# A change to a kernel

A Trainium2 kernel in raw Bass. Each change is traced through the code before it is run; then its result is given, and at the end why.

## The inputs

From the reference program:

~~~python
kernel_name = 'mk_vit_tower_d1_tok_img768_r4_bc7ff5'
~~~

The reference program's inputs, by name, type and shape:

~~~text
x: float32 [32, 3, 96, 96]
L0_tok_W: float32 [192, 768]
L0_tok_b: float32 [192]
L0_tok_ln_w: float32 [192]
L0_tok_ln_b: float32 [192]
L0_attn_ln_gamma: float32 [192]
L0_attn_ln_beta: float32 [192]
L0_attn_w_qkv: float32 [2304, 192]
L0_attn_w_out: float32 [192, 768]
L0_attn_b_out: float32 [192]
L0_ffn_wr: float32 [16, 192]
L0_ffn_w1: float32 [16, 768, 192]
L0_ffn_b1: float32 [16, 768]
L0_ffn_w2: float32 [16, 192, 768]
L0_ffn_b2: float32 [16, 192]
~~~

## The kernel

This version passes the check below. Parts that the changes do not touch are left out, as marked.

~~~python
from contextlib import ExitStack
import concourse.bass as bass
# ... lines 3 to 8 stand in the diff
ACT = mybir.ActivationFunctionType
AX = mybir.AxisListType
P = 128
IMAGES = 32
IMAGE = 36
TOKENS = IMAGES * IMAGE
PER_GROUP = 3
GROUP = PER_GROUP * IMAGE
GROUPS = -(-TOKENS // GROUP)
LAST = TOKENS - (GROUPS - 1) * GROUP
D = 192
DB = D - P
KB = DB + 1
PATCH = 768
PK = PATCH // P
HEADS = 12
DH = 64
INNER = HEADS * DH
UNITS = 3
UH = HEADS // UNITS
EXPERTS = 16
F = 768
FK = F // P
TOPK = 2
EPS = 1e-5
MASKED = -1e30
WINDOW = 256
WT = WINDOW // P
ROUNDS = -(-TOKENS // WINDOW)
QS = ROUNDS * WT
ROW = EXPERTS * QS
SLOTS = P * ROW
PAIRS = TOPK * TOKENS
FILLS = 5
LOOPED = 2
FIRST_LOOPED = 3
class Group:
    def __init__(self, at, i=None):
        self.no = at if i is None else i * 2 + at
        self.par = at % 2
        self.half = at // 2 if i is None else i + at // 2
        self.live = i is not None or 0 <= at < GROUPS
        self.n = LAST if i is None and at == GROUPS - 1 else GROUP
def due(count):
    return not isinstance(count, int) or count > 0
def held(eng, count):
    return count if isinstance(count, int) else eng.to_reg(count)
def pipeline(eng, iteration):
    for at in range(-2, FIRST_LOOPED):
        iteration(at, None)
    with eng.Fori(0, LOOPED) as i:
        iteration(FIRST_LOOPED, i)
        iteration(FIRST_LOOPED + 1, i)
# ... lines 62 to 69 stand in the diff
        def sb(name, shape, dt=F32):
            return ctx.enter_context(nc.sbuf_tensor(name, shape, dt))
        def bank(name, *dims):
            return ctx.enter_context(nc.psum_tensor(name, [P, *(dims or (512,))], F32))
# ... lines 74 to 81 stand in the diff
        tokb = sb("tokb", [P, D])
# ... lines 83 to 92 stand in the diff
        mask_r = sb("mask_r", [P, 2, GROUP], BF16)
        minus_half = sb("minus_half", [P, 1])
# ... lines 95 to 97 left out
        patch = sb("patch", [P, 2, PK * GROUP])
        lin = sb("lin", [P, D])
# ... lines 100 to 112 stand in the diff
        prob = sb("prob", [P, 2, UH, GROUP])
        prob_t = sb("prob_t", [P, 2, UH, GROUP])
        rsum = sb("rsum", [P, UH])
        cx = sb("cx", [P, 2, UH, DH])
# ... lines 117 to 122 stand in the diff
        gates_all = sb("gates_all", [P, GROUPS, TOPK])
# ... lines 124 to 143 left out
        rounds = sb("rounds", [1, 1], I32)
# ... lines 145 to 158 stand in the diff
        part = sb("part", [P, GROUPS, D])
        result = sb("result", [P, GROUPS, D])
        tok_ps = bank("tok_ps")
        turn_ps = bank("turn_ps")
        fill_ps = [bank("fill0_ps"), bank("fill1_ps")]
# ... lines 164 to 171 stand in the diff
        pads_made, pads_out = sem("pads_made"), sem("pads_out")
        zeroed = sem("zeroed")
        embed_done, xc_turned, fill_done = sem("embed_done"), sem("xc_turned"), sem("fill_done")
        score_done, prob_turned, av_done = sem("score_done"), sem("prob_turned"), sem("av_done")
# ... lines 176 to 184 stand in the diff
        max_ready, diff_ready, rsum_ready, ctx_ready = (
            sem(s) for s in ("max_ready", "diff_ready", "rsum_ready", "ctx_ready"))
        h2_ready, st4_ready, mv4_ready, z_ready = (
            sem(s) for s in ("h2_ready", "st4_ready", "mv4_ready", "z_ready"))
        top_ready, top_i_ready, top_e_ready, ldiff_ready = (
            sem(s) for s in ("top_ready", "top_i_ready", "top_e_ready", "ldiff_ready"))
        lsum_ready, lrec_ready, gates_ready = sem("lsum_ready"), sem("lrec_ready"), sem("gates_ready")
        onehot_ready, chosen_ready, seen_ready = sem("onehot_ready"), sem("chosen_ready"), sem("seen_ready")
        rank_ready, rank_i_ready, block_ready, slot_f_ready, slot_ready = (
            sem(s) for s in ("rank_ready", "rank_i_ready", "block_ready", "slot_f_ready", "slot_ready"))
        most_ready, most_i_ready, rounds_ready = sem("most_ready"), sem("most_i_ready"), sem("rounds_ready")
        halved, rows_ready = sem("halved"), sem("rows_ready")
        xt_ready, y_ready = sem("xt_ready"), sem("y_ready")
        part_ready, result_ready = sem("part_ready"), sem("result_ready")
# ... lines 199 to 215 stand in the diff
        TO0 = 1
        def unit_of(g, u):
            return UNITS * g.no + u, (g.par + u) % 2
        def scores_view(n):
            return score_ps[0:n, :, 0:2 * GROUP].rearrange("p e (j s) -> p e j s", j=2)[:, :, :, 0:n]
# ... lines 221 to 224 left out
        def _(sp):
            def load_patches(a):
                count = held(sp, a.no - 1)
                sp.wait_ge(begun, 1)
                if due(count):
                    sp.wait_ge(embed_done, count)
                dst = patch[:, a.par, 0:PK * a.n]
                src = patches_last if a.n == LAST else patches[bass.ds(a.no, 1)].rearrange("a p n -> (a p) n")
# ... lines 233 to 270 stand in the diff
                sp.wait_ge(slots_out[buf], 16 * TOPK * ((GROUPS + 1 - buf) // 2))
            sp.dma_start(table[:, :], slot_table.rearrange("(p s) a -> p (s a)", p=P)).then_inc(table_in, 16)
            sp.wait_ge(rounds_ready, 1)
            with sp.Fori(0, sp.value_load(rounds[0:1, 0:1], min_val=1, max_val=ROUNDS)) as r:
# ... lines 275 to 277 left out
                for buf in range(2):
# ... lines 279 to 288 stand in the diff
            sp.dma_start(y_back[0:LAST, G1, :], rows[G1 * GROUP:, :]).then_inc(y_in, 16)
            sp.wait_ge(result_ready, GROUPS)
            sp.dma_start(out[0:G1 * GROUP, :].rearrange("(g t) n -> t g n", g=G1), result[0:GROUP, 0:G1, :]).then_inc(all_out, 16)
            sp.dma_start(out[G1 * GROUP:, :], result[0:LAST, G1, :]).then_inc(all_out, 16)
            sp.wait_ge(all_out, 32)
# ... lines 294 to 315 stand in the diff
                               base=IMAGE - 1, pattern=[[0, 2], [-1, GROUP]], channel_multiplier=IMAGE).then_inc(const, 1)
            pool.iota(pads[:, :], pattern=[[1, ROW]], base=PAIRS, channel_multiplier=ROW).then_inc(pads_made, 1)
            pool.iota(pairs[:, :, :], pattern=[[TOPK * GROUP, GROUPS], [1, TOPK]], base=0,
                      channel_multiplier=TOPK).then_inc(pads_made, 1)
# ... lines 320 to 324 left out
            def iteration(at, i):
                d, a = Group(at - 1, i), Group(at + 2, i)
                if d.live:
                    count, count_free = held(pool, d.no + 1), held(pool, d.no)
# ... lines 329 to 333 left out
                if a.live:
                    count, count_free = held(pool, a.no + 1), held(pool, a.no)
                    pool.wait_ge(begun, 1)
                    pool.wait_ge(mv1_ready, count)
                    if due(count_free):
                        pool.wait_ge(h_ready, count_free)
                    rsqrt(a.n, mv1, 1.0, EPS, ve1, ve1_ready, rs1, rs1_ready, a.no)
                    count, count_free = held(pool, a.no + 1), held(pool, a.no)
# ... lines 342 to 355 stand in the diff
                        pool.wait_ge(slots_out[d.par], d.half * (16 * TOPK))
                    pool.tensor_copy(pair[0:d.n, d.par, :],
                                     pairs[0:d.n, bass.ds(d.no, 1), :].rearrange("p a n -> p (a n)")).then_inc(pair_ready, 1)
                    count, count_free = held(pool, d.no + 1), held(pool, d.no + 1)
                    pool.wait_ge(begun, 1)
                    pool.wait_ge(pair_ready, count)
# ... lines 362 to 364 left out
                    for k in range(TOPK):
                        pool.indirect_dma_start(
                            slot_table, bass.IndirectOffsetOnAxis(ap=slot[0:d.n, d.par, k:k + 1], axis=0),
                            pair[0:d.n, d.par, k:k + 1], None).then_inc(slots_out[d.par], 16)
            pipeline(pool, iteration)
            def gather(buf, col, n):
                pool.tensor_copy(from_row[:, buf, :], table_z[:, bass.ds(col, WT)]).then_inc(from_ready, 1)
                count = held(pool, n + 1)
                pool.wait_ge(begun, 1)
# ... lines 374 to 380 stand in the diff
            for buf in range(2):
                pool.wait_ge(z_out[buf], 16 * ((GROUPS + 1 - buf) // 2))
            gather(0, 0, 0)
            gather(1, QS, 1)
            pool.tensor_copy(to_row[:, 0, :], table[:, 0:WT]).then_inc(to_ready, 1)
            pool.wait_ge(rounds_ready, 1)
            with pool.Fori(0, pool.value_load(rounds[0:1, 0:1], min_val=1, max_val=ROUNDS)) as r:
                def pair_of_experts(j, last):
                    half = r * (EXPERTS // 2) + j
                    for buf in range(2):
# ... lines 391 to 394 left out
                        count, count_y = held(pool, n + (1 + TO0)), held(pool, n + (1 + Y0))
# ... lines 396 to 410 left out
            for buf in range(2):
                pool.wait_ge(zg_in[buf], halves * (16 * WT) + 16 * WT)
        @block.scalar
        def _(act):
            def turn_xn(a):
# ... lines 416 to 425 stand in the diff
                if f < UNITS:
                    if due(b.no * UNITS + (f + 1 - 2 * UNITS)):
                        act.wait_ge(score_done, b.no * UNITS + (f + 1 - 2 * UNITS))
                    act.activation(qk[:, b.par, f, :, 0:b.n],
                                   ps[:, 0:UH * GROUP].rearrange("p (c t) -> p c t", c=UH)[:, :, 0:b.n],
                                   ACT.Copy).then_inc(fill_read, 1)
                else:
                    half = HEADS // 2
# ... lines 434 to 438 left out
            def exp(g, u):
                no, buf = unit_of(g, u)
                act.wait_ge(diff_ready, no + 1)
                act.activation(prob[0:g.n, buf, :, 0:g.n], prob[0:g.n, buf, :, 0:g.n], ACT.Exp,
                               scale=DH ** -0.5).then_inc(exp_ready, 1)
# ... lines 444 to 470 left out
            def iteration(at, i):
# ... lines 472 to 499 left out
                if b.live:
# ... lines 501 to 528 stand in the diff
            def embed_stats(a):
                dve.wait_ge(embed_done, a.no + 1)
                dve.tensor_tensor(lin[0:a.n, :], tok_ps[0:a.n, 0:D], tokb[0:a.n, :], ALU.add).then_inc(lin_ready, 1)
                dve.wait_ge(lin_ready, a.no + 1)
                dve.bn_stats(st1[0:a.n, :], lin[0:a.n, :]).then_inc(st1_ready, 1)
                count = held(dve, a.no + 1)
# ... lines 535 to 537 left out
            def embed_norm(a):
# ... lines 539 to 548 left out
                dve.bn_stats(st2[0:a.n, :], h[0:a.n, a.par, :]).then_inc(st2_ready, 1)
                count = held(dve, a.no + 1)
                dve.wait_ge(begun, 1)
                dve.wait_ge(st2_ready, count)
                dve.bn_aggr(mv2[0:a.n, :], st2[0:a.n, :]).then_inc(mv2_ready, 1)
# ... lines 554 to 563 stand in the diff
                dve.tensor_reduce(nmax[0:g.n, buf, :].rearrange("p (e j) -> p e j", e=2), scores_view(g.n), AX.X, ALU.max,
                                  negate=True).then_inc(max_ready, 1)
                dve.wait_ge(max_ready, no + 1)
                if due(no - 1):
# ... lines 568 to 582 left out
            def residual(d):
# ... lines 584 to 592 left out
                count = held(dve, d.no + 1)
                dve.wait_ge(begun, 1)
                dve.wait_ge(st4_ready, count)
                dve.bn_aggr(mv4[0:d.n, :], st4[0:d.n, :]).then_inc(mv4_ready, 1)
            def norm_z(d):
                dve.wait_ge(mv4_ready, d.no + 1)
# ... lines 599 to 606 stand in the diff
                n, logits = d.n, turn_ps[0:d.n, 256:256 + EXPERTS]
                count = held(dve, d.no + 1)
                dve.wait_ge(begun, 1)
                dve.wait_ge(logits_done, count)
                dve.max(top[0:n, :], logits).then_inc(top_ready, 1)
                count = held(dve, d.no + 1)
# ... lines 613 to 667 left out
            def iteration(at, i):
# ... lines 669 to 687 left out
                if d.live:
# ... lines 689 to 694 stand in the diff
                    slots(d)
                if g.live:
# ... lines 697 to 707 stand in the diff
            dve.wait_ge(most_ready, 1)
            dve.tensor_scalar(most_i[:, :], most[:, :], float(WINDOW - 1), None, ALU.add).then_inc(most_i_ready, 1)
# ... lines 710 to 714 left out
            dve.tensor_scalar(table_z[:, :], table_h[:, :], float(TOKENS - 1), None, ALU.min).then_inc(rows_ready, 1)
            def turned(buf, steps, before_last=0):
# ... lines 717 to 724 stand in the diff
            with dve.Fori(0, dve.value_load(rounds[0:1, 0:1], min_val=1, max_val=ROUNDS)) as r:
# ... lines 726 to 731 stand in the diff
                        dve.tensor_tensor(y[:, buf, :, :],
                                          score_ps[:, buf, 0:WT * D].rearrange("p (t n) -> p t n", t=WT),
                                          b2all[:, bass.ds(j * 2 + buf, 1), :].to_broadcast([P, WT, D]),
                                          ALU.add).then_inc(y_ready, 1)
# ... lines 736 to 745 left out
        def _(pe):
            def embed(a):
                pe.wait_ge(patch_in[a.par], a.half * 16 + 16)
                if due(a.no - 2):
                    pe.wait_ge(h2_ready, a.no - 2)
                if due(a.no):
                    pe.wait_ge(lin_ready, a.no)
                for k in range(PK):
# ... lines 754 to 786 stand in the diff
                pe.wait_ge(fill_read, g.no * FILLS + (u + 1))
                if due(no):
                    pe.wait_ge(diff_ready, no)
                for e in range(2):
                    pe.matmul(score_ps[0:g.n, e, 0:2 * GROUP], mask_l[:, 0:g.n],
                              mask_r[:, :, :].rearrange("p j s -> p (j s)"), start=True, stop=False,
                              skip_group_check=True)
                for e in range(2):
                    for j in range(2):
                        rows = slice(DH * e, DH * e + DH)
                        mm = pe.matmul(score_ps[0:g.n, e, j * GROUP:j * GROUP + g.n], qk[rows, g.par, u, j, 0:g.n],
                                       qk[rows, g.par, u, 2 + j, 0:g.n], start=False, stop=True, skip_group_check=True)
                mm.then_inc(score_done, 1)
            def turn_prob(g, u):
# ... lines 801 to 804 left out
                for c in range(UH):
                    mm = pe.transpose(prob_ps[0:g.n, c * GROUP:c * GROUP + g.n], prob[0:g.n, buf, c, 0:g.n],
                                      ident[0:g.n, 0:g.n])
                mm.then_inc(prob_turned, 1)
            def attend(g, u):
# ... lines 810 to 814 left out
                for c in range(UH):
                    e, j = divmod(c, 2)
                    at = 2 * j + e
                    mm = pe.matmul(ctx_ps[0:g.n, at * (DH + 1):(at + 1) * (DH + 1)], prob_t[0:g.n, buf, c, 0:g.n],
                                   v[0:g.n, g.par, UH * u + at, :], start=True, stop=True)
                mm.then_inc(av_done, 1)
            def turn_ctx(g, u):
                no, buf = unit_of(g, u)
                pe.wait_ge(ctx_ready, no + 1)
                for j in range(2):
                    at = UH * (DH + 1) + j * GROUP
                    mm = pe.transpose(ctx_ps[:, at:at + g.n],
# ... lines 827 to 829 left out
            def project(g):
# ... lines 831 to 834 left out
                for k in range(PK):
                    mm = pe.matmul(tok_ps[0:g.n, 0:D], cx_t[:, g.par, k, 0:g.n], wo[:, k, :],
# ... lines 837 to 849 left out
            def ranks(d):
# ... lines 851 to 855 left out
                o = turn_ps[0:d.n, 288:288 + EXPERTS]
                pe.matmul(o, before[0:d.n, 0:d.n], chosen[0:d.n, d.par, :], start=True, stop=False)
# ... lines 858 to 863 stand in the diff
                    fill(b, 0)
# ... lines 865 to 895 left out
                if b.live:
                    fill(b, 4)
                if g.live:
# ... lines 899 to 907 stand in the diff
            pe.matmul(tok_ps[0:1, 256:256 + EXPERTS], ones[:, 0:1], seen[:, 1 - final.par, :],
                      start=True, stop=True).then_inc(count_done, 1)
            def turn_tokens(buf, half, n):
                pe.wait_ge(zg_in[buf], half * (16 * WT) + 16 * WT)
# ... lines 912 to 919 stand in the diff
            pe.sem_inc(y_done, Y0)
            pe.wait_ge(rounds_ready, 1)
            with pe.Fori(0, pe.value_load(rounds[0:1, 0:1], min_val=1, max_val=ROUNDS)) as r:
                with pe.Fori(0, EXPERTS // 2) as j:
                    for buf in range(2):
# ... lines 925 to 950 stand in the diff
    import concourse.bacc as bacc
    from concourse.bass_utils import run_bass_kernel_spmd
# ... lines 953 to 958 stand in the diff
        "patches": feats[:, :, :G1 * GROUP].reshape(PK, P, G1, GROUP).transpose(2, 1, 0, 3).reshape(G1, P, -1),
        "patches_last": feats[:, :, G1 * GROUP:].transpose(1, 0, 2).reshape(P, -1),
# ... lines 961 to 971 stand in the diff
    given, args = {}, []
    for name in INPUTS:
        a = np.ascontiguousarray(arrays[name])
        given[f"in_{name}"] = a
        args.append(nc.dram_tensor(f"in_{name}", a.shape, mybir.dt.from_np(a.dtype), kind="ExternalInput").ap())
# ... lines 977 to 980 left out
~~~

## The check

Each version is built for the chip and then run in the instruction-level simulator with its race detector on. The run must end, and the outputs must be finite and agree with the reference within bounds. A version can fail by a data race, a semaphore race, a deadlock, NaN or inf, wrong values, a read of memory that it has not written, or a refusal by the build. The simulator fills memory that was never written with NaN and refuses most reads of bytes that still belong to an earlier tile.

## Change 1, to the kernel above

~~~diff
--- before.py
+++ after.py
@@ -3,6 +3,7 @@
 from concourse import mybir
 F32 = mybir.dt.float32
 BF16 = mybir.dt.bfloat16
+F16 = mybir.dt.float16
 I32 = mybir.dt.int32
 U32 = mybir.dt.uint32
 ALU = mybir.AluOpType
@@ -62,8 +63,8 @@
     for at in range(FIRST_LOOPED + 2 * LOOPED, GROUPS + 1):
         iteration(at, None)
 def vit_block(nc, patches, patches_last, tok_w, tok_b, tok_ln_w, tok_ln_b, gamma, beta, w_qkv, w_out, b_out,
-              w_router, w1, b1, w2, b2, out):
-    z_rows = nc.dram_tensor("z_rows", [TOKENS, D], F32, kind="Internal").ap()
+              w_router, w1, w2, b2, out):
+    z_rows = nc.dram_tensor("z_rows", [TOKENS, 2 * D], F16, kind="Internal").ap()
     slot_table = nc.dram_tensor("slot_table", [SLOTS, 1], I32, kind="Internal").ap()
     y_rows = nc.dram_tensor("y_rows", [PAIRS + SLOTS, D], F32, kind="Internal").ap()
     with ExitStack() as ctx:
@@ -74,8 +75,8 @@
         def sem(name):
             return ctx.enter_context(nc.semaphore(name))
         tokw = sb("tokw", [P, PK, D])
-        wqkv_a = sb("wqkv_a", [P, 3 * INNER])
-        wqkv_b = sb("wqkv_b", [P, 3 * INNER])
+        stage = sb("stage", [P, 2, 3 * INNER])
+        wqkv = sb("wqkv", [P, 2, 2, 3 * INNER], F16)
         wo = sb("wo", [P, PK, D])
         wr_a = sb("wr_a", [P, EXPERTS])
         wr_b = sb("wr_b", [P, EXPERTS])
@@ -83,10 +84,11 @@
         lnw = sb("lnw", [P, D])
         lnb = sb("lnb", [P, D])
         bo = sb("bo", [P, D])
-        gb_a = sb("gb_a", [P, 2])
-        gb_b = sb("gb_b", [P, 2])
+        gam = sb("gam", [P, D])
+        bet = sb("bet", [P, D])
         b2all = sb("b2all", [P, EXPERTS, D])
         ident = sb("ident", [P, P])
+        ident16 = sb("ident16", [P, P], F16)
         before = sb("before", [P, P], BF16)
         ones = sb("ones", [P, P], BF16)
         mask_l = sb("mask_l", [P, GROUP], BF16)
@@ -100,13 +102,14 @@
         lnc = sb("lnc", [P, D])
         h = sb("h", [P, 2, D])
         xc = sb("xc", [P, D])
+        xf = sb("xf", [P, D])
+        xs = sb("xs", [P, 2, D], F16)
         st1, st2, st4 = (sb(f"st{k}", [P, 6]) for k in (1, 2, 4))
         mv1, mv2, mv4 = (sb(f"mv{k}", [P, 2]) for k in (1, 2, 4))
         ve1, ve2, ve4 = (sb(f"ve{k}", [P, 1]) for k in (1, 2, 4))
         rs1, rs2, rs4 = (sb(f"rs{k}", [P, 1]) for k in (1, 2, 4))
         hb_all = sb("hb_all", [P, GROUPS, D])
-        xn_a = sb("xn_a", [P, 2, GROUP])
-        xn_b = sb("xn_b", [P, 2, GROUP])
+        xn = sb("xn", [P, 2, 3, GROUP], F16)
         qk = sb("qk", [P, 2, UNITS, UH, GROUP])
         v = sb("v", [P, 2, HEADS, DH + 1])
         nmax = sb("nmax", [P, 2, UH])
@@ -117,6 +120,7 @@
         cx_t = sb("cx_t", [P, 2, PK, GROUP])
         h2 = sb("h2", [P, 2, D])
         z = sb("z", [P, 2, D])
+        zs = sb("zs", [P, 2, 2, D], F16)
         zt_a = sb("zt_a", [P, GROUP])
         zt_b = sb("zt_b", [P, GROUP])
         base_all = sb("base_all", [P, GROUPS, D])
@@ -145,14 +149,12 @@
         table = sb("table", [P, ROW], I32)
         table_h = sb("table_h", [P, ROW], I32)
         table_z = sb("table_z", [P, ROW], I32)
-        w1_a = sb("w1_a", [P, 2, F])
-        w1_b = sb("w1_b", [P, 2, F])
-        w2_s = sb("w2_s", [P, 2, FK, D])
+        w1_s = sb("w1_s", [P, 2, 2, 2, F], F16)
+        w2_s = sb("w2_s", [P, 2, FK * D + FK])
         from_row = sb("from_row", [P, 2, WT], I32)
         to_row = sb("to_row", [P, 2, WT], I32)
-        zg = sb("zg", [P, 2, WT, D])
-        xt_a = sb("xt_a", [P, 2, WINDOW])
-        xt_b = sb("xt_b", [P, 2, WINDOW])
+        zg = sb("zg", [P, 2, WT, 2, D], F16)
+        xt = sb("xt", [P, 2, 3, WINDOW], F16)
         hid = sb("hid", [P, 2, FK, WINDOW])
         y = sb("y", [P, 2, WT, D])
         y_back = sb("y_back", [P, GROUPS, TOPK * D])
@@ -164,8 +166,11 @@
         score_ps = bank("score_ps", 2, 512)
         prob_ps = bank("prob_ps")
         ctx_ps = bank("ctx_ps")
+        turn16_ps = turn_ps[:, :].bitcast(F16)
+        w1_stage = stage[:, :, 0:2 * F]
         hid_ps = [fill_ps[0], fill_ps[1], prob_ps]
         tokw_in, rows_in, qkv_in, wo_in = sem("tokw_in"), sem("rows_in"), sem("qkv_in"), sem("wo_in")
+        b2_in = sem("b2_in")
         patch_in = [sem("patch_in0"), sem("patch_in1")]
         begun = sem("begun")
         const = sem("const")
@@ -176,9 +181,12 @@
         ctx_turned, proj_done, z_turned = sem("ctx_turned"), sem("proj_done"), sem("z_turned")
         logits_done, rank_done, count_done = sem("logits_done"), sem("rank_done"), sem("count_done")
         hid_done, zg_turned, y_done = sem("hid_done"), sem("zg_turned"), sem("y_done")
+        qkv_high, w1_high = sem("qkv_high"), sem("w1_high")
         xn_ready, fill_read, exp_ready = sem("xn_ready"), sem("fill_read"), sem("exp_ready")
         prob_t_ready, ctx_t_ready, zt_ready = sem("prob_t_ready"), sem("ctx_t_ready"), sem("zt_ready")
         lexp_ready, gelu_ready = sem("lexp_ready"), sem("gelu_ready")
+        qkv_low, w1_low = sem("qkv_low"), sem("w1_low")
+        xf_ready, xs_high, xs_ready = sem("xf_ready"), sem("xs_high"), sem("xs_ready")
         lin_ready, st1_ready, mv1_ready, lnc_ready, h_ready = (
             sem(s) for s in ("lin_ready", "st1_ready", "mv1_ready", "lnc_ready", "h_ready"))
         st2_ready, mv2_ready, xc_ready = sem("st2_ready"), sem("mv2_ready"), sem("xc_ready")
@@ -199,17 +207,18 @@
         ve1_ready, rs1_ready, ve2_ready, rs2_ready, ve4_ready, rs4_ready = (
             sem(s) for s in ("ve1_ready", "rs1_ready", "ve2_ready", "rs2_ready", "ve4_ready", "rs4_ready"))
         hb_ready, base_ready, pair_ready = sem("hb_ready"), sem("base_ready"), sem("pair_ready")
+        zs_high, zs_ready = sem("zs_high"), sem("zs_ready")
         from_ready, to_ready = sem("from_ready"), sem("to_ready")
         z_out = [sem("z_out0"), sem("z_out1")]
         slots_out = [sem("slots_out0"), sem("slots_out1")]
         table_in = sem("table_in")
-        w_in = [sem("w_in0"), sem("w_in1")]
+        w1_in = [sem("w1_in0"), sem("w1_in1")]
+        w2_in = [sem("w2_in0"), sem("w2_in1")]
         zg_in = [sem("zg_in0"), sem("zg_in1")]
         y_out = [sem("y_out0"), sem("y_out1")]
         y_in = sem("y_in")
         all_out = sem("all_out")
-        W_DMAS = 4
-        CONSTS = 6
+        CONSTS = 7
         Y0 = 2
         GELU0 = 3
         HID0 = 1
@@ -233,38 +242,36 @@
                 sp.dma_start(dst, src).then_inc(patch_in[a.par], 16)
             sp.dma_start(tokw[:, :, :], tok_w.rearrange("p (k n) -> p k n", k=PK)).then_inc(tokw_in, 16)
             load_patches(Group(0))
-            for tile, row in ((tokb, tok_b), (lnw, tok_ln_w), (lnb, tok_ln_b), (bo, b_out)):
+            for tile, row in ((tokb, tok_b), (lnw, tok_ln_w), (lnb, tok_ln_b), (gam, gamma), (bet, beta),
+                              (bo, b_out)):
                 sp.dma_start(tile[:, :], row.rearrange("(a n) -> a n", a=1).to_broadcast([P, D])).then_inc(rows_in, 16)
-            for c, col in enumerate((gamma, beta)):
-                column = col.rearrange("(n a) -> n a", a=1)
-                sp.dma_start(gb_a[:, c:c + 1], column[0:P, :]).then_inc(rows_in, 16)
-                sp.dma_start(gb_b[0:DB, c:c + 1], column[P:D, :]).then_inc(rows_in, 16)
             load_patches(Group(1))
-            sp.dma_start(wqkv_a[:, :], w_qkv[0:P, :]).then_inc(qkv_in, 16)
-            sp.dma_start(wqkv_b[0:DB, :], w_qkv[P:D, :]).then_inc(qkv_in, 16)
+            sp.dma_start(stage[:, :, :], w_qkv.rearrange("p (c n) -> p c n", c=2)).then_inc(qkv_in, 16)
             sp.dma_start(wo[:, :, :], w_out.rearrange("p (k n) -> p k n", k=PK)).then_inc(wo_in, 16)
             sp.dma_start(wr_a[:, :], w_router[0:P, :]).then_inc(wo_in, 16)
             sp.dma_start(wr_b[0:DB, :], w_router[P:D, :]).then_inc(wo_in, 16)
             sp.wait_ge(pads_made, 1)
             sp.dma_start(slot_table.rearrange("(p s) a -> p (s a)", p=P), pads[:, :]).then_inc(pads_out, 16)
             sp.dma_start(b2all[:, :, :], b2.rearrange("e n -> (e n)").rearrange("(a n) -> a n", a=1)
-                         .to_broadcast([P, EXPERTS * D]).rearrange("p (e n) -> p e n", e=EXPERTS)).then_inc(rows_in, 16)
+                         .to_broadcast([P, EXPERTS * D]).rearrange("p (e n) -> p e n", e=EXPERTS)).then_inc(b2_in, 16)
             def iteration(at, i):
                 d, a = Group(at - 1, i), Group(at + 2, i)
                 if a.live and at >= 0:
                     load_patches(a)
                 if d.live:
-                    sp.wait_ge(z_ready, d.no + 1)
-                    sp.dma_start(z_rows[bass.ds(d.no * GROUP, d.n), :], z[0:d.n, d.par, :]).then_inc(z_out[d.par], 16)
+                    sp.wait_ge(zs_ready, d.no + 1)
+                    sp.dma_start(z_rows[bass.ds(d.no * GROUP, d.n), :],
+                                 zs[0:d.n, d.par, :, :].rearrange("p c n -> p (c n)")).then_inc(z_out[d.par], 16)
             pipeline(sp, iteration)
             def load_expert(buf, e, n):
+                one = bass.ds(e, 1)
+                if not isinstance(n, int):
+                    sp.wait_ge(w1_low, n - 1)
+                sp.dma_start(w1_stage[:, buf, :], w1[one].rearrange("a p n -> (a p) n")).then_inc(w1_in[buf], 16)
                 if not isinstance(n, int):
                     sp.wait_ge(y_done, n - 1 + Y0)
-                one = bass.ds(e, 1)
-                sp.dma_start(w1_a[:, buf, :], w1[one, 0:P, :].rearrange("a p n -> (a p) n")).then_inc(w_in[buf], 16)
-                sp.dma_start(w1_b[0:DB, buf, :], w1[one, P:D, :].rearrange("a p n -> (a p) n")).then_inc(w_in[buf], 16)
-                sp.dma_start(w1_b[DB:KB, buf, :], b1[one, :]).then_inc(w_in[buf], 16)
-                sp.dma_start(w2_s[:, buf, :, :], w2[one].rearrange("a p (k n) -> (a p) k n", k=FK)).then_inc(w_in[buf], 16)
+                sp.dma_start(w2_s[:, buf, :], w2[one].rearrange("a p n -> (a p) n")).then_inc(w2_in[buf], 16)
+            sp.wait_ge(qkv_low, 2)
             load_expert(0, 0, 0)
             load_expert(1, 1, 1)
             for buf in range(2):
@@ -279,10 +286,11 @@
                     load_expert(buf, buf, r * EXPERTS + (EXPERTS + buf))
             steps = sp.value_load(rounds[0:1, 0:1], min_val=1, max_val=ROUNDS) * (EXPERTS // 2)
             for buf in range(2):
-                count, count_free = held(sp, steps * (16 * W_DMAS) + 16 * W_DMAS), held(sp, steps * (16 * WT))
+                count, count_y = held(sp, steps * 16 + 16), held(sp, steps * (16 * WT))
                 sp.wait_ge(begun, 1)
-                sp.wait_ge(w_in[buf], count)
-                sp.wait_ge(y_out[buf], count_free)
+                sp.wait_ge(w1_in[buf], count)
+                sp.wait_ge(w2_in[buf], count)
+                sp.wait_ge(y_out[buf], count_y)
             G1 = GROUPS - 1
             rows = y_rows[0:PAIRS, :].rearrange("(t k) n -> t (k n)", k=TOPK)
             sp.dma_start(y_back[0:GROUP, 0:G1, :], rows[0:G1 * GROUP, :].rearrange("(g t) n -> t g n", g=G1)).then_inc(y_in, 16)
@@ -294,22 +302,24 @@
         @block.gpsimd
         def _(pool):
             pool.memset(ident[:, :], 0.0).then_inc(begun, 1)
+            pool.memset(ident16[:, :], 0.0).then_inc(zeroed, 1)
             pool.memset(before[:, :], 1.0).then_inc(zeroed, 1)
             pool.memset(mask_l[:, :], 1.0).then_inc(zeroed, 1)
             pool.memset(mask_r[:, :, :], 0.0).then_inc(zeroed, 1)
             pool.memset(ones[:, :], 1.0).then_inc(const, 1)
             pool.memset(minus_half[:, :], -0.5).then_inc(const, 1)
             pool.wait_ge(begun, 1)
-            pool.wait_ge(zeroed, 3)
-            pool.affine_select(out=ident[:, :], in_=ident[:, :], compare_op=ALU.not_equal, fill=1.0,
-                               base=0, pattern=[[-1, P]], channel_multiplier=1).then_inc(const, 1)
+            pool.wait_ge(zeroed, 4)
+            for tile in (ident, ident16):
+                pool.affine_select(out=tile[:, :], in_=tile[:, :], compare_op=ALU.not_equal, fill=1.0,
+                                   base=0, pattern=[[-1, P]], channel_multiplier=1).then_inc(const, 1)
             pool.affine_select(out=before[:, :], in_=before[:, :], compare_op=ALU.is_gt, fill=0.0,
                                base=0, pattern=[[1, P]], channel_multiplier=-1).then_inc(const, 1)
             pool.affine_select(out=mask_l[:, :], in_=mask_l[:, :], compare_op=ALU.is_ge, fill=0.0,
                                base=0, pattern=[[1, GROUP]], channel_multiplier=-IMAGE).then_inc(zeroed, 1)
             pool.affine_select(out=mask_r[:, :, :], in_=mask_r[:, :, :], compare_op=ALU.is_ge, fill=MASKED,
                                base=0, pattern=[[0, 2], [1, GROUP]], channel_multiplier=-IMAGE).then_inc(zeroed, 1)
-            pool.wait_ge(zeroed, 5)
+            pool.wait_ge(zeroed, 6)
             pool.affine_select(out=mask_l[:, :], in_=mask_l[:, :], compare_op=ALU.is_ge, fill=0.0,
                                base=IMAGE - 1, pattern=[[-1, GROUP]], channel_multiplier=IMAGE).then_inc(const, 1)
             pool.affine_select(out=mask_r[:, :, :], in_=mask_r[:, :, :], compare_op=ALU.is_ge, fill=MASKED,
@@ -342,14 +352,20 @@
                     pool.wait_ge(begun, 1)
                     pool.wait_ge(mv2_ready, count)
                     if due(count_free):
-                        pool.wait_ge(xc_ready, count_free)
+                        pool.wait_ge(xf_ready, count_free)
                     rsqrt(a.n, mv2, 1.0 + EPS, EPS * EPS, ve2, ve2_ready, rs2, rs2_ready, a.no)
                     if at == -2:
-                        pool.wait_ge(rows_in, 16 * 9)
+                        pool.wait_ge(rows_in, 16 * 6)
                     pool.tensor_tensor(hb_all[0:a.n, bass.ds(a.no, 1), :].rearrange("p a n -> p (a n)"),
                                        h[0:a.n, a.par, :], bo[0:a.n, :], ALU.add).then_inc(hb_ready, 1)
                 if d.live:
                     pool.wait_ge(z_ready, d.no + 1)
+                    if due(d.half * 16):
+                        pool.wait_ge(z_out[d.par], d.half * 16)
+                    pool.tensor_copy(zs[0:d.n, d.par, 0, :], z[0:d.n, d.par, :]).then_inc(zs_high, 1)
+                    pool.wait_ge(zs_high, d.no + 1)
+                    pool.tensor_tensor(zs[0:d.n, d.par, 1, :], z[0:d.n, d.par, :], zs[0:d.n, d.par, 0, :],
+                                       ALU.subtract).then_inc(zs_ready, 1)
                     pool.tensor_tensor(base_all[0:d.n, bass.ds(d.no, 1), :].rearrange("p a n -> p (a n)"),
                                        h2[0:d.n, d.par, :], z[0:d.n, d.par, :], ALU.add).then_inc(base_ready, 1)
                     if due(d.half * (16 * TOPK)):
@@ -374,7 +390,7 @@
                 pool.wait_ge(from_ready, count)
                 for t in range(WT):
                     pool.indirect_dma_start(
-                        zg[:, buf, t, :], None, z_rows,
+                        zg[:, buf, t, :, :].rearrange("p c n -> p (c n)"), None, z_rows,
                         bass.IndirectOffsetOnAxis(ap=from_row[:, buf, t:t + 1], axis=0)).then_inc(zg_in[buf], 16)
             pool.sem_inc(to_ready, TO0)
             pool.wait_ge(rows_ready, 1)
@@ -416,10 +432,9 @@
                 act.wait_ge(xc_turned, a.no + 1)
                 if due(a.no * FILLS - FILLS):
                     act.wait_ge(fill_done, a.no * FILLS - FILLS)
-                act.activation(xn_a[:, a.par, 0:a.n], turn_ps[:, 0:a.n], ACT.Identity,
-                               bias=gb_a[:, 1:2], scale=gb_a[:, 0:1])
-                act.activation(xn_b[0:DB, a.par, 0:a.n], turn_ps[0:DB, P:P + a.n], ACT.Identity,
-                               bias=gb_b[0:DB, 1:2], scale=gb_b[0:DB, 0:1]).then_inc(xn_ready, 1)
+                act.activation(xn[:, a.par, :, 0:a.n],
+                               turn16_ps[:, 0:3 * GROUP].rearrange("p (c t) -> p c t", c=3)[:, :, 0:a.n],
+                               ACT.Copy).then_inc(xn_ready, 1)
             def read_fill(b, f):
                 ps = fill_ps[(b.par + f) % 2]
                 act.wait_ge(fill_done, b.no * FILLS + (f + 1))
@@ -501,28 +516,39 @@
                     read_fill(b, 4)
                 if g.live:
                     turn_ctx(g, 2)
-            act.wait_ge(rows_in, 16 * 9)
+            act.wait_ge(qkv_in, 16)
+            for c in range(2):
+                act.activation(wqkv[:, 0, c, :], stage[:, c, :], ACT.Copy).then_inc(qkv_high, 1)
             pipeline(act, iteration)
+            def high(buf, c, half):
+                act.wait_ge(w1_in[buf], half * 16 + 16)
+                return act.activation(w1_s[:, buf, 0, c, :], w1_stage[:, buf, c * F:(c + 1) * F], ACT.Copy)
+            for c in range(2):
+                high(0, c, 0).then_inc(w1_high, 1)
             act.sem_inc(gelu_ready, GELU0)
             act.wait_ge(rounds_ready, 1)
             with act.Fori(0, act.value_load(rounds[0:1, 0:1], min_val=1, max_val=ROUNDS)) as r:
                 with act.Fori(0, EXPERTS // 2) as j:
                     for buf in range(2):
                         n = r * EXPERTS + j * 2 + buf
+                        half = r * (EXPERTS // 2) + j
                         act.wait_ge(y_done, n - 1 + Y0)
+                        act.wait_ge(w2_in[buf], half * 16 + 16)
                         for c in range(FK // 2):
+                            if c < 2:
+                                if c == 0:
+                                    act.wait_ge(hid_done, n * 3 + HID0)
+                                high(1 - buf, c, half + buf).then_inc(w1_high, 1)
                             act.wait_ge(hid_done, n * 3 + (c + 1 + HID0))
-                            act.activation(hid[:, buf, 2 * c:2 * c + 2, :],
-                                           hid_ps[c][:, :].rearrange("p (k t) -> p k t", k=2),
-                                           ACT.Gelu).then_inc(gelu_ready, 1)
+                            for k in (2 * c, 2 * c + 1):
+                                op = act.activation(hid[:, buf, k, :],
+                                                    hid_ps[c][:, (k % 2) * WINDOW:(k % 2 + 1) * WINDOW], ACT.Gelu,
+                                                    bias=w2_s[:, buf, FK * D + k:FK * D + k + 1])
+                            op.then_inc(gelu_ready, 1)
         @block.vector
         def _(dve):
             dve.memset(v[:, :, :, DH:DH + 1], 1.0).then_inc(const, 1)
-            for tile in (xn_b, xt_b):
-                for buf in range(2):
-                    dve.memset(tile[DB:KB, buf, :], 0.0 if tile is xn_b else 1.0).then_inc(const, 1)
             dve.memset(zt_b[DB:KB, :], 0.0).then_inc(const, 1)
-            dve.memset(wqkv_b[DB:KB, :], 0.0).then_inc(const, 1)
             dve.memset(wr_b[DB:KB, :], 0.0).then_inc(const, 1)
             dve.memset(seen[:, :, :], 0.0).then_inc(const, 1)
             dve.memset(experts[:, :], 0.0).then_inc(const, 1)
@@ -554,10 +580,17 @@
             def centre(a):
                 dve.wait_ge(mv2_ready, a.no + 1)
                 dve.wait_ge(rs2_ready, a.no + 1)
+                dve.scalar_tensor_tensor(xc[0:a.n, :], h[0:a.n, a.par, :], mv2[0:a.n, 0:1], gam[0:a.n, :],
+                                         ALU.subtract, ALU.mult).then_inc(xc_ready, 1)
+                dve.wait_ge(xc_ready, a.no + 1)
+                dve.scalar_tensor_tensor(xf[0:a.n, :], xc[0:a.n, :], rs2[0:a.n, :], bet[0:a.n, :],
+                                         ALU.mult, ALU.add).then_inc(xf_ready, 1)
+                dve.wait_ge(xf_ready, a.no + 1)
                 if due(a.no):
                     dve.wait_ge(xc_turned, a.no)
-                dve.tensor_scalar(xc[0:a.n, :], h[0:a.n, a.par, :], mv2[0:a.n, 0:1], rs2[0:a.n, :],
-                                  ALU.subtract, ALU.mult).then_inc(xc_ready, 1)
+                dve.tensor_copy(xs[0:a.n, 0, :], xf[0:a.n, :]).then_inc(xs_high, 1)
+                dve.wait_ge(xs_high, a.no + 1)
+                dve.tensor_tensor(xs[0:a.n, 1, :], xf[0:a.n, :], xs[0:a.n, 0, :], ALU.subtract).then_inc(xs_ready, 1)
             def scores_less_max(g, u):
                 no, buf = unit_of(g, u)
                 dve.wait_ge(score_done, no + 1)
@@ -599,8 +632,6 @@
                 dve.wait_ge(rs4_ready, d.no + 1)
                 if due(d.no - 1):
                     dve.wait_ge(z_turned, d.no - 1)
-                if due(d.half * 16):
-                    dve.wait_ge(z_out[d.par], d.half * 16)
                 dve.tensor_scalar(z[0:d.n, d.par, :], h2[0:d.n, d.par, :], mv4[0:d.n, 0:1], rs4[0:d.n, :],
                                   ALU.subtract, ALU.mult).then_inc(z_ready, 1)
             def choose(d):
@@ -689,6 +720,11 @@
                     gates(d)
                 if a.live:
                     centre(a)
+                if at == -2:
+                    for c in range(2):
+                        dve.wait_ge(qkv_high, c + 1)
+                        dve.tensor_tensor(wqkv[:, 1, c, :], stage[:, c, :], wqkv[:, 0, c, :],
+                                          ALU.subtract).then_inc(qkv_low, 1)
                 if g.live:
                     context(g, 1)
                 if d.live:
@@ -697,11 +733,11 @@
                     context(g, 2)
             for e in range(1, EXPERTS):
                 if e == 1:
-                    dve.wait_ge(const, CONSTS + 10)
+                    dve.wait_ge(const, CONSTS + 5)
                 op = dve.memset(experts[:, e:e + 1], float(e))
             op.then_inc(const, 1)
-            dve.wait_ge(const, CONSTS + 11)
-            dve.wait_ge(rows_in, 16 * 9)
+            dve.wait_ge(const, CONSTS + 6)
+            dve.wait_ge(rows_in, 16 * 6)
             pipeline(dve, iteration)
             dve.wait_ge(count_done, 1)
             dve.tensor_reduce(most[:, :], tok_ps[0:1, 256:256 + EXPERTS], AX.X, ALU.max).then_inc(most_ready, 1)
@@ -717,8 +753,14 @@
                 dve.wait_ge(zg_turned, steps + 1)
                 if not isinstance(steps, int):
                     dve.wait_ge(hid_done, before_last * 3 + HID0)
-                dve.tensor_copy(xt_a[:, buf, :], turn_ps[:, 0:WINDOW])
-                dve.tensor_copy(xt_b[0:DB, buf, :], turn_ps[0:DB, WINDOW:2 * WINDOW]).then_inc(xt_ready, 1)
+                dve.tensor_copy(xt[:, buf, :, :],
+                                turn16_ps[:, 0:3 * WINDOW].rearrange("p (c t) -> p c t", c=3)).then_inc(xt_ready, 1)
+            def low(buf, n):
+                dve.wait_ge(w1_high, n * 2 + 2)
+                dve.tensor_tensor(w1_s[:, buf, 1, :, :].rearrange("p c n -> p (c n)"), w1_stage[:, buf, :],
+                                  w1_s[:, buf, 0, :, :].rearrange("p c n -> p (c n)"), ALU.subtract).then_inc(w1_low, 1)
+            low(0, 0)
+            dve.wait_ge(b2_in, 16)
             turned(0, 0)
             dve.sem_inc(y_ready, Y0)
             dve.wait_ge(rounds_ready, 1)
@@ -726,6 +768,7 @@
                 with dve.Fori(0, EXPERTS // 2) as j:
                     for buf in range(2):
                         n = r * EXPERTS + j * 2 + buf
+                        low(1 - buf, n + 1)
                         turned(1 - buf, n + 1, n)
                         dve.wait_ge(y_done, n + 1 + Y0)
                         dve.wait_ge(to_ready, n + TO0)
@@ -754,33 +797,43 @@
                     mm = pe.matmul(tok_ps[0:a.n, 0:D], patch[:, a.par, k * a.n:(k + 1) * a.n], tokw[:, k, :],
                                    start=k == 0, stop=k == PK - 1)
                 mm.then_inc(embed_done, 1)
+            def split_products(o, weights, tokens, flip=False):
+                steps = [(weights(0, 0), tokens(0)), (weights(0, 0), tokens(1)), (weights(1, 0), tokens(0)),
+                         (weights(0, 1), tokens(2)), (weights(1, 1), tokens(2))]
+                for k, (w, x) in enumerate(steps):
+                    left, right = (x, w) if flip else (w, x)
+                    mm = pe.matmul(o, left, right, start=k == 0, stop=k == len(steps) - 1)
+                return mm
+            def turn16(n, src, t, width):
+                pe.transpose(turn16_ps[:, t:t + n], src[:, 0, 0:P], ident16[0:n, 0:n])
+                pe.transpose(turn16_ps[:, width + t:width + t + n], src[:, 1, 0:P], ident16[0:n, 0:n])
+                return pe.transpose(turn16_ps[:, 2 * width + t:2 * width + t + n], src[:, :, P:D], ident16[0:n, 0:n])
             def turn(n, src):
                 pe.transpose(turn_ps[:, 0:n], src[:, 0:P], ident[0:n, 0:n])
                 return pe.transpose(turn_ps[0:DB, P:P + n], src[:, P:D], ident[0:n, 0:n])
             def turn_xc(a):
-                pe.wait_ge(xc_ready, a.no + 1)
+                pe.wait_ge(xs_ready, a.no + 1)
                 if due(a.no):
                     pe.wait_ge(xn_ready, a.no)
                 if due(a.no - 2):
                     pe.wait_ge(rank_ready, a.no - 2)
-                turn(a.n, xc[0:a.n, :]).then_inc(xc_turned, 1)
+                turn16(a.n, xs[0:a.n, :, :], 0, GROUP).then_inc(xc_turned, 1)
             def fill(b, f):
                 ps = fill_ps[(b.par + f) % 2]
                 pe.wait_ge(xn_ready, b.no + 1)
                 if due(b.no * FILLS + (f - 1)):
                     pe.wait_ge(fill_read, b.no * FILLS + (f - 1))
-                xa, xb = xn_a[:, b.par, 0:b.n], xn_b[0:KB, b.par, 0:b.n]
+                tokens = lambda c: xn[:, b.par, c, 0:b.n]
                 if f < UNITS:
                     for c in range(UH):
                         at = (c // 2) * INNER + (2 * f + c % 2) * P
-                        o = ps[:, c * GROUP:c * GROUP + b.n]
-                        pe.matmul(o, wqkv_a[:, at:at + P], xa, start=True, stop=False)
-                        mm = pe.matmul(o, wqkv_b[0:KB, at:at + P], xb, start=False, stop=True)
+                        mm = split_products(ps[:, c * GROUP:c * GROUP + b.n], lambda low, c: wqkv[:, low, c, at:at + P],
+                                            tokens)
                 else:
                     width = INNER // 2
                     at = 2 * INNER + (f - UNITS) * width
-                    pe.matmul(ps[0:b.n, 0:width], xa, wqkv_a[:, at:at + width], start=True, stop=False)
-                    mm = pe.matmul(ps[0:b.n, 0:width], xb, wqkv_b[0:KB, at:at + width], start=False, stop=True)
+                    mm = split_products(ps[0:b.n, 0:width], lambda low, c: wqkv[:, low, c, at:at + width], tokens,
+                                        flip=True)
                 mm.then_inc(fill_done, 1)
             def scores(g, u):
                 no, _ = unit_of(g, u)
@@ -858,6 +911,10 @@
                 pe.matmul(o, ones[:, 0:d.n], seen[:, d.par, :], start=False, stop=True).then_inc(rank_done, 1)
             def iteration(at, i):
                 g, d, b, a = (Group(at + k, i) for k in (0, -1, 1, 2))
+                if at == -1:
+                    pe.wait_ge(qkv_low, 2)
+                if at == 0:
+                    pe.wait_ge(wo_in, 48)
                 if g.live:
                     scores(g, 0)
                 if b.live:
@@ -899,9 +956,7 @@
                     turn_ctx(g, 2)
                     project(g)
             pe.wait_ge(tokw_in, 16)
-            pe.wait_ge(const, CONSTS + 11)
-            pe.wait_ge(qkv_in, 32)
-            pe.wait_ge(wo_in, 48)
+            pe.wait_ge(const, CONSTS + 6)
             pipeline(pe, iteration)
             final = Group(GROUPS - 1)
             pe.wait_ge(seen_ready, GROUPS)
@@ -912,8 +967,7 @@
                 if due(n):
                     pe.wait_ge(xt_ready, n)
                 for t in range(WT):
-                    pe.transpose(turn_ps[:, t * P:(t + 1) * P], zg[:, buf, t, 0:P], ident[:, :])
-                    mm = pe.transpose(turn_ps[0:DB, WINDOW + t * P:WINDOW + (t + 1) * P], zg[:, buf, t, P:D], ident[:, :])
+                    mm = turn16(P, zg[:, buf, t, :, :], t * P, WINDOW)
                 mm.then_inc(zg_turned, 1)
             pe.sem_inc(hid_done, HID0)
             turn_tokens(0, 0, 0)
@@ -925,26 +979,27 @@
                         n = r * EXPERTS + j * 2 + buf
                         half = r * (EXPERTS // 2) + j
                         pe.wait_ge(xt_ready, n + 1)
-                        pe.wait_ge(w_in[buf], half * (16 * W_DMAS) + 16 * W_DMAS)
+                        pe.wait_ge(w1_low, n + 1)
                         for c in range(FK // 2):
                             pe.wait_ge(gelu_ready, n * 3 + (c - 2 + GELU0))
                             for k in (2 * c, 2 * c + 1):
                                 o = hid_ps[c][:, (k % 2) * WINDOW:(k % 2 + 1) * WINDOW]
                                 cols = slice(k * P, (k + 1) * P)
-                                pe.matmul(o, w1_a[:, buf, cols], xt_a[:, buf, :], start=True, stop=False)
-                                mm = pe.matmul(o, w1_b[0:KB, buf, cols], xt_b[0:KB, buf, :], start=False, stop=True)
+                                mm = split_products(o, lambda low, c: w1_s[:, buf, low, c, cols],
+                                                    lambda c: xt[:, buf, c, :])
                             mm.then_inc(hid_done, 1)
                         turn_tokens(1 - buf, half + buf, n + 1)
                         pe.wait_ge(y_ready, n - 1 + Y0)
+                        pe.wait_ge(w2_in[buf], half * 16 + 16)
                         for t in range(WT):
                             for k in range(FK):
                                 if t == 0 and k % 2 == 0:
                                     pe.wait_ge(gelu_ready, n * 3 + (k // 2 + 1 + GELU0))
                                 mm = pe.matmul(score_ps[:, buf, t * D:(t + 1) * D], hid[:, buf, k, t * P:(t + 1) * P],
-                                               w2_s[:, buf, k, :], start=k == 0, stop=k == FK - 1)
+                                               w2_s[:, buf, k * D:(k + 1) * D], start=k == 0, stop=k == FK - 1)
                         mm.then_inc(y_done, 1)
 INPUTS = ["patches", "patches_last", "tok_w", "tok_b", "tok_ln_w", "tok_ln_b", "gamma", "beta", "w_qkv", "w_out",
-          "b_out", "w_router", "w1", "b1", "w2", "b2"]
+          "b_out", "w_router", "w1", "w2", "b2"]
 def kernel(x, L0_tok_W, L0_tok_b, L0_tok_ln_w, L0_tok_ln_b, L0_attn_ln_gamma, L0_attn_ln_beta, L0_attn_w_qkv,
            L0_attn_w_out, L0_attn_b_out, L0_ffn_wr, L0_ffn_w1, L0_ffn_b1, L0_ffn_w2, L0_ffn_b2):
     import numpy as np
@@ -953,6 +1008,8 @@
     def chunked(w):
         w = np.asarray(w)
         return w.T.reshape(-1, P, w.shape[0]).transpose(1, 0, 2).reshape(P, -1)
+    def rows_twice(w):
+        return np.concatenate([w[..., 0:P, :], np.concatenate([w[..., P:D, :]] * 2, axis=-2)], axis=-1)
     G1 = GROUPS - 1
     feats = np.asarray(x).reshape(IMAGES, 3, 6, 16, 6, 16).transpose(1, 3, 5, 0, 2, 4).reshape(PK, P, TOKENS)
     arrays = {
@@ -961,11 +1018,13 @@
         "tok_w": chunked(L0_tok_W),
         "tok_b": L0_tok_b, "tok_ln_w": L0_tok_ln_w, "tok_ln_b": L0_tok_ln_b,
         "gamma": L0_attn_ln_gamma, "beta": L0_attn_ln_beta,
-        "w_qkv": np.asarray(L0_attn_w_qkv).T,
+        "w_qkv": rows_twice(np.asarray(L0_attn_w_qkv).T),
         "w_out": chunked(L0_attn_w_out), "b_out": L0_attn_b_out,
         "w_router": np.asarray(L0_ffn_wr).T,
-        "w1": np.asarray(L0_ffn_w1).transpose(0, 2, 1), "b1": L0_ffn_b1,
-        "w2": np.asarray(L0_ffn_w2).reshape(EXPERTS, D, FK, P).transpose(0, 3, 2, 1).reshape(EXPERTS, P, -1),
+        "w1": rows_twice(np.asarray(L0_ffn_w1).transpose(0, 2, 1)),
+        "w2": np.concatenate([
+            np.asarray(L0_ffn_w2).reshape(EXPERTS, D, FK, P).transpose(0, 3, 2, 1).reshape(EXPERTS, P, -1),
+            np.asarray(L0_ffn_b1).reshape(EXPERTS, FK, P).transpose(0, 2, 1)], axis=2),
         "b2": L0_ffn_b2,
     }
     nc = bacc.Bacc("TRN2", target_bir_lowering=False, num_devices=1)
~~~

### Trace

**1. Hunks in order.**
- F16 is added. `b1` leaves the arguments. `z_rows` becomes [1152, 384] f16.
- SBUF: `stage`, `wqkv`, `gam`, `bet`, `ident16`, `xf`, `xs`, `xn`, `zs`, `w1_s`, a wider `w2_s`, f16 `zg` and `xt` replace the old tiles.
- PSUM: `turn16_ps` is an f16 view of bank `turn_ps`.
- Semaphores: `b2_in`, `qkv_high/low`, `w1_high/low`, `xf_ready`, `xs_high/ready`, `zs_high/ready`; `w_in` splits into `w1_in`, `w2_in`; CONSTS is 7.
- SP: six row loads, one `stage` load, `zs` stores, new `load_expert` waits.
- Pool: `ident16`, the `zs` split, row and free counts.
- ACT: high halves, one xn copy, Gelu with bias.
- DVE: fewer memsets, new `centre`, low halves, new `turned`.
- PE: `split_products`, `turn16`, moved waits.
- Host: `rows_twice`, and b1 appended to w2.

**2. Space.** GROUPS = 11, LAST = 72, ROW = 160.
- Weights: stage 18432, wqkv 18432, tokw 4608, wo 4608, wr 128, six rows 4608, b2all 12288: 63104.
- Constants 1928 and patch 5184 give 70216. lin/lnc/xc/xf 3072, h 1536, xs 768: 75592.
- hb_all 8448, xn 1296, qk 10368, v 6240, prob pair 6912, cx 2048, cx_t 5184: 116088.
- h2/z/zs 4608, zt 864, base_all 8448: 130008. Three tables and pads 2560: 132568.
- w1_s 12288, w2_s 9264, zg 3072, xt 3072, hid 12288, y 3072: 175624.
- y_back 16896, part and result 16896: 209416.

The Trainium skill's SBUF page leaves about 208 KiB after the scratch. The remainder is about 3,400 bytes. The small tiles shown (st, mv, ve, rs, nmax, rsum, gates_all, row indices) are about 300. Lines 95-97 and 124-143 hide others, likely small routing tiles. They likely fit, but the sum cannot be completed.

**3. Constants.** Pool adds to `const`: ones, minus_half, ident, ident16, before, mask_l, mask_r = 7. DVE adds v, zt_b, wr_b, seen, experts = 5, then 1. The waits are CONSTS + 5 = 12 and CONSTS + 6 = 13. `zeroed` has four memsets, then two selects: 4 and 6. The counts agree.

**4. Loads.** `rows_in` receives 6 × 16 = 96, and Pool and DVE wait for 96. `b2all` is read only in the y add, behind `b2_in` 16. The host array for qkv is [128, 4608], which is `stage`'s shape; chunk 1 holds rows 128-191 twice. Chunk 2 of the tokens holds high columns 128-191 in partitions 0-63 and their low halves in 64-127.

**5. Does the product come out complete?** Chunk 0 takes Whi·xhi, Whi·xlo, Wlo·xhi. Chunk 1 takes [Whi;Whi] and [Wlo;Wlo] against [xhi;xlo], which is all four terms. Only Wlo·xlo of chunk 0 is dropped, near 2^-22. The lambdas shadow `c` but run inside the call, with `at` current. Start is set on the first of five only, and the groups in a bank are closed one after another, so a later start cannot harm an open group. Low halves near 1e-5 are f16 subnormals with spacing 6e-8, still fine against the weight.

**6. f16 transposes.** Output starts are 0, 108, 216 f16 elements, or multiples of 128: all on 4-byte boundaries, with counts 108, 72 or 128, all even. The skill's PSUM page says a 2-byte transpose then lands each element at its own address. Extents are 648 and 1536 bytes, inside the 2 KiB bank. The first stays below logits at fp32 column 256 and ranks at 288. Output dtype equals input dtype.

The third transpose takes `src[:, :, P:D]`, [n, 2, 64] with chunk step 192. That is partition dimension plus two element steps, legal as an operand. Whether the builder's transpose takes three dimensions is not printed; the source in `turn_ctx` also supplies 128 columns, but its line is partly left out.

**7. `centre`.** (h − mean)·gam goes to xc, xc·rs + bet to xf: a normalization with both parameters. Each result is waited for before its read. Pool reuses ve2/rs2 after `xf_ready`, the last read of rs2. xs is rewritten after `xc_turned` a.no. xf of the next group: DVE waits `embed_done` a.no + 1; if PE's `turn_xc` of the previous group precedes that embed, it has waited `xs_ready`. No gap is seen.

**8. qkv start.** ACT waits `qkv_in` 16, makes two highs; DVE at −2 makes two lows after `centre(0)`. PE at −2 needs only embed and `xs_ready` 1; at −1 it waits `qkv_low` 2 before fill(0). No cycle. `wo` is first used in project(0) at at = 0, after `wo_in` 48; the router comes later.

**9. z and zs.** Could z be overwritten while Pool still reads it, now that `z_out` no longer holds norm_z? norm_z(d) waits `rs4_ready` d.no + 1; Pool issues that rsqrt after the zs and base reads of d − 1, so those of d − 2 are past too. Each core takes its share in order. Pool's zs reuse waits `z_out[par]` ≥ half·16: d = 2 waits 16, store 0; d = 10 waits 80, store 8. SP stores after `zs_ready`. Pool's own read of zs high sits behind `zs_high`. Final z_out counts 96 and 80 match 6 and 5 stores.

**10. Expert weights.** `w1_stage` uses 1536 of 2304 columns and is loaded after `qkv_low` 2, when ACT and DVE have both read stage. Load n waits `w1_low` n − 1, i.e. low(n − 2), which itself follows high(n − 2). w2 waits y_done n + 1, i.e. expert n − 2; ACT's bias reads precede it through gelu_ready.

ACT in trip n makes high(n + 1): n = 0 waits w1_in[1] 16; n = 1 waits w1_in[0] 32. It first waits hid_done 3n + 1, all of expert n − 1, the last reader of that w1_s half. w1_high reaches 2n + 4, exactly low(n + 1)'s wait. PE waits w1_low n + 1.
Last trip N − 1: high(N) uses SP's extra load in buffer 0, whose wait is w1_low N − 1. Load N + 1 waits w1_low N, reached. Ending waits steps·16 + 16 match one load per step plus one each.

**11. Cycle check.** DVE trip n waits for high(n + 1, 1), which follows gelu c = 0 of n. That needs PE's hid c = 0 of n, which needs xt_ready n + 1 and w1_low n + 1 from DVE trip n − 1. ACT's y_done n + 1 needs y_ready n − 1, older still. The chain goes backward in n, so it ends.

**12. Gelu and tokens.** b1 is laid [E, P, FK]; `bias` column FK·D + k matches hidden unit k·128 + p. w2_in precedes it. xt[1 − buf] is rewritten after hid_done 3n + 1. The gather moves 384 f16 to `zg`, matching `z_rows` rows.

**13. Weighing.** No printed line gives a race, hang or wrong value. The riskiest new access is ACT's write into the alternate `w1_s` half, closed by `act.wait_ge(hid_done, n * 3 + HID0)`. What remains is refusal by the build: a space margin of at most 3.5 KB before hidden small tiles, and the three-dimensional transpose operand. Both are possible rather than shown. The forecast is a pass.

Verdict before the run: it passes the check (chance of passing: 79 in 100).

### Result

The version was refused by the build.

~~~text
AssertionError: matmul: the stationary operand (lhsT) lowers to [[384, 108], [192, 2], [1, 64]], which must be a [K, M] pattern with exactly one free dimension (got 3 dims including the partition dim); slice or rearrange lhsT so its free dims merge (the compiler back end: "RHS AP can only have one free dimension")
  line 59, in pipeline: iteration(at, None)
  line 952, in iteration: turn_xc(a)
  line 820, in turn_xc: turn16(a.n, xs[0:a.n, :, :], 0, GROUP).then_inc(xc_turned, 1)
  line 810, in turn16: return pe.transpose(turn16_ps[:, 2 * width + t:2 * width + t + n], src[:, :, P:D], ident16[0:n, 0:n])
~~~

## Trying a fix

Step 6 left open whether the builder's transpose takes three dimensions. The message settles it: here the stationary operand must lower to exactly one free dimension. In `turn16`, called by `turn_xc`, the added third transpose reads `src[:, :, P:D]` of `xs`. Its pattern [[384, 108], [192, 2], [1, 64]] covers 108 token rows and two runs of 64 columns whose starts lie 192 apart, so the free dimensions cannot merge. The `zg` call in `turn_tokens` has the same slip. A repair can put the high tail and the low tail side by side in both sources. Storing the low half with its last 64 columns first does that: the row becomes high 0:192, low tail, low 0:128. `z_rows` and the gather carry this order unchanged, and no output needs another start partition.

~~~diff
--- before.py
+++ after.py
@@ -260,5 +260,5 @@
                     load_patches(a)
                 if d.live:
-                    sp.wait_ge(zs_ready, d.no + 1)
+                    sp.wait_ge(zs_ready, d.no * 2 + 2)
                     sp.dma_start(z_rows[bass.ds(d.no * GROUP, d.n), :],
                                  zs[0:d.n, d.par, :, :].rearrange("p c n -> p (c n)")).then_inc(z_out[d.par], 16)
@@ -365,5 +365,7 @@
                     pool.tensor_copy(zs[0:d.n, d.par, 0, :], z[0:d.n, d.par, :]).then_inc(zs_high, 1)
                     pool.wait_ge(zs_high, d.no + 1)
-                    pool.tensor_tensor(zs[0:d.n, d.par, 1, :], z[0:d.n, d.par, :], zs[0:d.n, d.par, 0, :],
+                    pool.tensor_tensor(zs[0:d.n, d.par, 1, 0:DB], z[0:d.n, d.par, P:D], zs[0:d.n, d.par, 0, P:D],
+                                       ALU.subtract).then_inc(zs_ready, 1)
+                    pool.tensor_tensor(zs[0:d.n, d.par, 1, DB:D], z[0:d.n, d.par, 0:P], zs[0:d.n, d.par, 0, 0:P],
                                        ALU.subtract).then_inc(zs_ready, 1)
                     pool.tensor_tensor(base_all[0:d.n, bass.ds(d.no, 1), :].rearrange("p a n -> p (a n)"),
@@ -591,5 +593,8 @@
                 dve.tensor_copy(xs[0:a.n, 0, :], xf[0:a.n, :]).then_inc(xs_high, 1)
                 dve.wait_ge(xs_high, a.no + 1)
-                dve.tensor_tensor(xs[0:a.n, 1, :], xf[0:a.n, :], xs[0:a.n, 0, :], ALU.subtract).then_inc(xs_ready, 1)
+                dve.tensor_tensor(xs[0:a.n, 1, 0:DB], xf[0:a.n, P:D], xs[0:a.n, 0, P:D],
+                                  ALU.subtract).then_inc(xs_ready, 1)
+                dve.tensor_tensor(xs[0:a.n, 1, DB:D], xf[0:a.n, 0:P], xs[0:a.n, 0, 0:P],
+                                  ALU.subtract).then_inc(xs_ready, 1)
             def scores_less_max(g, u):
                 no, buf = unit_of(g, u)
@@ -806,12 +811,13 @@
                 return mm
             def turn16(n, src, t, width):
-                pe.transpose(turn16_ps[:, t:t + n], src[:, 0, 0:P], ident16[0:n, 0:n])
-                pe.transpose(turn16_ps[:, width + t:width + t + n], src[:, 1, 0:P], ident16[0:n, 0:n])
-                return pe.transpose(turn16_ps[:, 2 * width + t:2 * width + t + n], src[:, :, P:D], ident16[0:n, 0:n])
+                flat = src.rearrange("p c n -> p (c n)")
+                pe.transpose(turn16_ps[:, t:t + n], flat[:, 0:P], ident16[0:n, 0:n])
+                pe.transpose(turn16_ps[:, width + t:width + t + n], flat[:, 2 * P:2 * D], ident16[0:n, 0:n])
+                return pe.transpose(turn16_ps[:, 2 * width + t:2 * width + t + n], flat[:, P:2 * P], ident16[0:n, 0:n])
             def turn(n, src):
                 pe.transpose(turn_ps[:, 0:n], src[:, 0:P], ident[0:n, 0:n])
                 return pe.transpose(turn_ps[0:DB, P:P + n], src[:, P:D], ident[0:n, 0:n])
             def turn_xc(a):
-                pe.wait_ge(xs_ready, a.no + 1)
+                pe.wait_ge(xs_ready, a.no * 2 + 2)
                 if due(a.no):
                     pe.wait_ge(xn_ready, a.no)
~~~

All three sources in `turn16` are now contiguous runs of 128 columns, for `xs` and for `zg`, and the token chunks keep the order that `split_products` expects. Each low half takes two subtractions, and the waits count both: two per group on `xs_ready` and `zs_ready`. No tile grows. What remains is a fault that the refusal hid, in the untested f16 PSUM view or a wait elsewhere in the large change. Chance of passing: 75 in 100.

The patched version passed the check.

The run confirms the cause and the patch: the build accepts all three transposes, and values and races pass. The patched version was not run on a chip. The fault itself is cured, for both `xs` and `zg`, and the split into f16 halves is kept. The price is one more subtraction per group on DVE and on Pool, with both counted in the waits. The message names only the `xs` call; that the `zg` call broke the same rule follows from the printed code, and no run tested the hunks for `xs` and `zs` apart.

## Why change 1 failed

The deciding rule comes from the build's message: the stationary operand of a matmul without `perf_mode=DoubleRow`, and so the source of a transpose, may have only one free dimension once the free dims that can merge have merged. Before the change `turn` kept to it: its sources `src[:, 0:P]` and `src[:, P:D]` were each a single run of one fp32 row.

On a chip. The build refuses this version, so no program exists and nothing reaches a chip.

The trace in hindsight. Step 6 went wrong. It had the right operand, "[n, 2, 64] with chunk step 192", then wrote "That is partition dimension plus two element steps, legal as an operand". It assumed that the general operand form also holds for the stationary side of a matmul. It then left the transpose question open by pointing to `turn_ctx`, where the lines that give the source are left out. Step 13 listed this operand as a possible refusal but still forecast a pass.

The other fully printed stationary operands, such as `prob[0:g.n, buf, c, 0:g.n]` and the removed `zg[:, buf, t, 0:P]`, each have one free run. That was a cue, though not proof of the rule.

The tile sum of 209416 bytes in step 2 recounts correctly, and no tile changes size in the patched version. Its pass shows that the space margin, the other worry of step 13, was enough.

To carry over. When a change gives a transpose, or a matmul without `perf_mode=DoubleRow`, a stationary operand with more than one free dimension, such as a slice across two packed halves, write out its step/count pairs and check that the free dimensions merge into one: where both counts are above 1, the outer step must equal the inner count times the inner step.
